# Audio tower: DCT frames, rotary decay attention, table-sine feed-forward, output projection

A Trainium2 kernel in Tile, and a series of changes to it. Each change is traced through the code, then its result is given.

Each of 32 sequences passes through `attention` (DCT, layer norm, rotary softmax attention with decay, group norm, second layer norm), which leaves its transposed rows in `xT_d`. `ffn_round` then takes a ring of up to eight sequences, walks 32 units by 4 chunks in slots of 24, turns `xT` into table indices in `ix`, takes sines on ACT and accumulates them on PE against the `hot` tiles into `pa` banks. `output` projects the stored sums and adds the residual. Apart from a few constants, all work is first listed in `Plan` with declared reads and writes; `emit` derives predecessors from those lists and calls each op's function only after all its predecessors, using durations to choose among ready ops and to lend some DVE ops to ACT. Tiles of the feed-forward rotate through small index sets handed out by `place`, and `now` maps each index to its current tile.

## The inputs

The reference program's inputs, by name, type and shape:

~~~text
x: float32 [32, 160000]
L0_attn_W_Q: float32 [8, 512, 64]
L0_attn_W_K: float32 [8, 512, 64]
L0_attn_W_V: float32 [8, 512, 64]
L0_attn_W_G: float32 [512, 512]
L0_attn_W_O: float32 [512, 512]
L0_attn_gn_weight: float32 [512]
L0_attn_gn_bias: float32 [512]
L0_ffn_W: float32 [256, 512]
L0_ffn_B_param: float32 [256, 512]
L0_ffn_attn_cos: float32 [256, 512]
L0_ffn_attn_sin: float32 [256, 512]
L0_ffn_proj_cos_w: float32 [512, 256]
L0_ffn_proj_sin_w: float32 [512, 256]
~~~

## The kernel

This version passes the check below.

~~~python
import heapq
import math
from contextlib import ExitStack
import numpy as np
import concourse.bass as bass
import concourse.tile as tile
from concourse import mybir
from concourse._compat import with_exitstack
from concourse.masks import make_identity
F32 = mybir.dt.float32
I32 = mybir.dt.int32
I16 = mybir.dt.int16
AF = mybir.ActivationFunctionType
ALU = mybir.AluOpType
AX = mybir.AxisListType
PSUM = bass.MemoryType.PSUM
DRAM = bass.MemoryType.DRAM
P = 128
HOP = 512
H, DH = 8, 64
NF = 256
LUT = 4096
NC4 = HOP // P
EPS = 1e-5
SHARE = dict(rows=5.0, copy=2.5, norm=11.0, turn=0.7, rotary=4.2, scores=6.4, exps=1.5, head=3.5,
             pair=0.8, gate=3.5, silu=0.8, group=7.0, affine=5.0)
TIMES = dict(rows=3, copy=5, norm=2, turn=4, rotary=4, scores=4, exps=1, head=8, pair=4, gate=1,
             silu=1, group=1, affine=1)
WHOLE = sum(SHARE[k] * TIMES[k] for k in SHARE)
RING = 8
UNITS = 32
SLOT = 24
STARTS = (0, 2, 5, 7, 9, 10, 11, 12, 13, 14, 15, 16, 17, 18, 19, 20, 21, 22, 23, 24, 25, 26, 27, 28,
          29, 30, 31, 32, 33, 34, 35, 36)
FROM, TO, LEAD, NARROW = -900.0, -899.0, 8.0, 2
NT = 3
TWO_PI32 = float(np.float32(2.0 * np.pi))
ANG = TWO_PI32 / LUT
PI32 = TWO_PI32 / 2.0
TO_IDX = float(np.float32(LUT / (2.0 * np.pi)))
RSQRT_SEED = 0x5F3759DF
DMA_NS = 500.0
class Plan:
    WAIT = 300.0
    LAND = 2500.0
    OWN = 0.8
    def __init__(self):
        self.ops = []
        self.other = {}
    def add(self, key, eng, dur, fn, r=(), w=(), other=None):
        if other:
            self.other[len(self.ops)] = other
        self.ops.append((key, eng, dur, fn, tuple(r), tuple(w)))
    def named(self, name):
        return {x for o in self.ops for x in (*o[4], *o[5]) if x[0] == name}
    def lend(self, t, e, at, free, ready, coming):
        if ready["ACT"] or free["ACT"] > t or (coming["ACT"] and coming["ACT"][0][0] <= t):
            return None
        while coming["DVE"] and coming["DVE"][0][0] <= t:
            _, i = heapq.heappop(coming["DVE"])
            heapq.heappush(ready["DVE"], (self.ops[i][0], i))
        for o in sorted(ready["DVE"])[int(free["DVE"] <= t):]:
            if o[1] in self.other:
                start = max(free["ACT"], at[o[1]])
                if coming["ACT"] and coming["ACT"][0][0] < start + self.OWN * self.other[o[1]][0]:
                    continue
                ready["DVE"].remove(o)
                heapq.heapify(ready["DVE"])
                return o[1], start
        return None
    def emit(self):
        ops = self.ops
        after = [[] for _ in ops]
        count = [0] * len(ops)
        writer, readers = {}, {}
        for i, (_, _, _, _, r, w) in enumerate(ops):
            before = set()
            for x in r:
                if x in writer:
                    before.add(writer[x])
            for x in w:
                if x in writer:
                    before.add(writer[x])
                before.update(readers.get(x, ()))
            before.discard(i)
            for b in before:
                after[b].append(i)
            count[i] = len(before)
            for x in r:
                readers.setdefault(x, []).append(i)
            for x in w:
                writer[x] = i
                readers[x] = []
        at = [0.0] * len(ops)
        free, ready, coming = {}, {}, {}
        for _, eng, _, _, _, _ in ops:
            free.setdefault(eng, 0.0)
            ready.setdefault(eng, [])
            coming.setdefault(eng, [])
        for i, n in enumerate(count):
            if n == 0:
                heapq.heappush(coming[ops[i][1]], (0.0, i))
        left = len(ops)
        while left:
            best = None
            for e in free:
                if ready[e]:
                    t = free[e]
                elif coming[e]:
                    t = max(free[e], coming[e][0][0])
                else:
                    continue
                if best is None or t < best[0]:
                    best = (t, e)
            t, e = best
            lent = self.lend(t, e, at, free, ready, coming)
            if lent:
                i, t = lent
                e = "ACT"
                dur, fn = self.other[i]
            else:
                while coming[e] and coming[e][0][0] <= t:
                    _, i = heapq.heappop(coming[e])
                    heapq.heappush(ready[e], (ops[i][0], i))
                _, i = heapq.heappop(ready[e])
                _, _, dur, fn, _, _ = ops[i]
            fn()
            free[e] = t + dur
            end = t + dur + (self.LAND if e == "SP" else 0.0)
            left -= 1
            for j in after[i]:
                same = ops[j][1] == e and e != "SP"
                at[j] = max(at[j], end + (0.0 if same else self.WAIT))
                count[j] -= 1
                if count[j] == 0:
                    heapq.heappush(coming[ops[j][1]], (at[j], j))
        return max(free.values())
@with_exitstack
def tile_audio_tower(ctx: ExitStack, tc: tile.TileContext, t: dict, out: bass.AP):
    nc = tc.nc
    n_seq, S = t["frames"].shape[0], t["frames"].shape[3]
    STEP = (S - 1) // NT
    N = S - STEP * (NT - 1)
    assert STEP + 1 == N <= P
    ROW0 = [i * STEP for i in range(NT)]
    N_RING = 2
    N_X, N_IX, N_TRIG, N_HOT, N_PA = 2, 5, 2, 8, 4
    const = ctx.enter_context(tc.tile_pool(name="const", bufs=1))
    psum = ctx.enter_context(tc.tile_pool(name="psum", bufs=1, space=PSUM))
    dram = ctx.enter_context(tc.tile_pool(name="dram", bufs=1, space=DRAM))
    ident = const.tile([P, P], F32, name="ident")
    make_identity(nc, ident)
    xT_d = dram.tile([P, NC4, n_seq * S], F32, name="xT_d")
    sums_d = dram.tile([NF // UNITS, 2, n_seq, UNITS, S], F32, name="sums_d")
    f_d = dram.tile([NF // UNITS, P, 2, NC4, UNITS], F32, name="f_d")
    wv_d = dram.tile([NC4, P, HOP], F32, name="wv_d")
    h_d = dram.tile([n_seq, S, HOP], F32, name="h_d")
    class Buffers:
        def __init__(self, name, pool, psum):
            self.name = name
            self.n_ring = 0
            self.rows_of = [(name, "h", g) for g in range(H // 2)]
            self.probs = [(name, "prob", a) for a in range(H)]
            def sb(key, *shape):
                return pool.tile([P, *shape], F32, name=f"{name}_{key}")
            self.ring = [sb(f"ring{i}", HOP) for i in range(N_RING)]
            self.u = sb("u", NC4, S)
            self.dec = [
                self.u[:, 2 * i : 2 * i + 2, :].rearrange("p c s -> p (c s)")[
                    :, : STEP * (NT - 1) + S] for i in range(2)]
            self.qk = [self.u[:, 2 * i : 2 * i + 2, :] for i in range(2)]
            self.h = sb("h", NT, HOP)
            flat = self.h.rearrange("p i d -> p (i d)")
            self.v = flat.rearrange("p (g j d) -> p j g d", g=NC4, j=NT)
            self.yT = flat.rearrange("p (g s) -> p g s", g=NC4)[:, :, :S]
            self.xnT = sb("xnT", NC4, S)
            self.prob = sb("prob", H, NT, S)
            wide = self.prob.rearrange("p a b s -> p (a b s)")
            self.wide = wide
            self.table, self.turn = (
                wide[:, a * NT * S : a * NT * S + 4 * S].rearrange("p (i s) -> p i s", s=S)
                for a in (H - 4, H - 2))
            self.raw = wide[:, H * NT * S - 2 * S :].rearrange("p (i s) -> p i s", s=S)
            self.room = self.probs[:3]
            self.hres = wide[:, : NT * HOP].rearrange("p (i d) -> p i d", d=HOP)
            self.sqT = wide[:, : NC4 * S].rearrange("p (c s) -> p c s", s=S)
            k = NC4 * S
            self.rT = wide[:H, k : k + S]
            self.of_head = wide[:, k + S : k + S + NC4 * H].rearrange("p (c h) -> p c h", h=H)
            k += S + NC4 * H
            self.head_w = wide[:H, k : k + NC4 * P].rearrange("p (c d) -> p c d", d=P)
            self.mx = [sb(f"mx{i}", 2) for i in range(2)]
            for key in ("sm", "gv", "gr", "gu"):
                setattr(self, key, sb(key, NT, H))
            self.st = sb("st", NT, nc.vector.BN_STATS_DIM)
            self.mv = sb("mv", NT, 2)
            for key in ("lv", "lr", "lu"):
                setattr(self, key, sb(key, NT))
            self.W = psum.tile([P, 4, 512], F32, name=f"{name}_W")
        def k(self, key, *i):
            return (self.name, key, *i)
        def banks(self, *i):
            return [self.k("W", x) for x in i]
        def every(self, key, n):
            return [self.k(key, x) for x in range(n)]
        def load(self, plan, key, src, r=()):
            i = self.n_ring % N_RING
            self.n_ring += 1
            plan.add(key, "SP", DMA_NS, lambda: nc.sync.dma_start(self.ring[i], src), r,
                     (self.k("ring", i),))
            return i
    def copy(plan, key, eng, n, dst, src, r, w):
        if eng == "ACT":
            plan.add(key, eng, 220 + 0.833 * n, lambda: nc.scalar.copy(dst, src), r, w)
        else:
            plan.add(key, eng, 160 + 1.042 * n, lambda: nc.vector.tensor_copy(dst, src), r, w,
                     (220 + 0.833 * n, lambda: nc.scalar.copy(dst, src)))
    def rsqrt(plan, key, val, r, u, kv, kr, ku, early):
        def seed():
            nc.vector.tensor_scalar(
                u.bitcast(I32), val.bitcast(I32), 1, None, ALU.logical_shift_right
            )
            nc.vector.tensor_scalar(
                r.bitcast(I32), u.bitcast(I32), -1.0, float(RSQRT_SEED), ALU.mult, ALU.add
            )
        def newton():
            for _ in range(3):
                nc.vector.scalar_tensor_tensor(u, r, -0.5, r, ALU.mult, ALU.mult)
                nc.vector.tensor_tensor(u, u, val, ALU.mult)
                nc.vector.scalar_tensor_tensor(r, u, 1.5, r, ALU.add, ALU.mult)
        def patient():
            for _ in range(3):
                nc.gpsimd.tensor_tensor(u, r, r, ALU.mult)
                nc.gpsimd.tensor_tensor(u, u, val, ALU.mult)
                nc.gpsimd.tensor_scalar(u, u, -0.5, 1.5, ALU.mult, ALU.add)
                nc.gpsimd.tensor_tensor(r, r, u, ALU.mult)
        plan.add(key, "DVE", 400, seed, (kv,), (kr, ku))
        if early:
            plan.add(key, "DVE", 1600, newton, (kv,), (kr, ku))
        else:
            plan.add(key, "POOL", 13000, patient, (kv,), (kr, ku))
    def layernorm(plan, key, x, early):
        for i in range(NT):
            def stats(i=i):
                nc.vector.bn_stats(x.st[:N, i, :], x.h[:N, i, :])
                nc.vector.bn_aggr(x.mv[:N, i, :], x.st[:N, i, :])
            plan.add(key, "DVE", 850, stats, x.rows_of, (x.k("mv", i),))
        plan.add(
            key, "DVE", 200,
            lambda: nc.vector.tensor_scalar(x.lv[:N], x.mv[:N, :, 1], 1.0, EPS, ALU.mult, ALU.add),
            x.every("mv", NT), (x.k("lv"),),
        )
        rsqrt(plan, key, x.lv[:N], x.lr[:N], x.lu[:N], x.k("lv"), x.k("lr"), x.k("lu"),
              early)
        for i in range(NT):
            plan.add(
                key, "DVE", 490,
                lambda i=i: nc.vector.tensor_scalar(
                    x.h[:N, i, :], x.h[:N, i, :], x.mv[:N, i, 0:1], x.lr[:N, i : i + 1],
                    ALU.subtract, ALU.mult,
                ),
                (x.k("mv", i), x.k("lr")), x.rows_of,
            )
    def transposed(plan, key, x):
        for c in range(NC4):
            def go(c=c):
                for i in range(NT):
                    nc.tensor.transpose(
                        x.W[:, c, ROW0[i] : ROW0[i] + N], x.h[:N, i, c * P : (c + 1) * P],
                        ident[:N, :N],
                    )
            plan.add(key, "PE", 400, go, x.rows_of, x.banks(c))
    def rows(plan, key, x, lhsT, src, r, order=range(NT), src_r=(), banks=(0, 1, 2)):
        for c in range(NC4):
            k = x.load(plan, key, src[c], src_r)
            for to, i in zip(banks, order):
                plan.add(
                    key, "PE", 970,
                    lambda c=c, i=i, k=k, to=to: nc.tensor.matmul(
                        x.W[:N, to, :], lhsT[:, c, ROW0[i] : ROW0[i] + N], x.ring[k],
                        start=(c == 0), stop=(c == NC4 - 1)
                    ),
                    (*r, x.k("ring", k)), x.banks(to),
                )
    def columns(plan, key, x, bank, src):
        k = x.load(plan, key, src)
        w = x.ring[k].rearrange("p (c n) -> p c n", n=P)
        for c in range(NC4):
            plan.add(
                key, "PE", 600,
                lambda c=c: nc.tensor.matmul(x.W[:, bank, :S], w[:, c, :], x.xnT[:, c, :],
                                             start=(c == 0), stop=(c == NC4 - 1)),
                (x.k("xnT"), x.k("ring", k)), x.banks(bank),
            )
    def attention(plan, keys, sq, x, eng, swap_m=None):
        done = [0.0]
        def step(stage=None):
            if stage:
                done[0] += SHARE[stage]
            return keys(done[0] / WHOLE)
        def residual(key, load):
            for i in range(NT):
                f0 = 1 if i and not load else 0
                d, s = h_d[sq, ROW0[i] + f0 : ROW0[i] + N, :], x.h[f0:N, i, :]
                if load:
                    plan.add(key, "SP", DMA_NS, lambda d=d, s=s: nc.sync.dma_start(s, d),
                             (("h_d", sq),), x.rows_of)
                else:
                    plan.add(key, "SP", DMA_NS, lambda d=d, s=s: nc.sync.dma_start(d, s),
                             x.rows_of, (("h_d", sq),))
        hs, probs, room, us = x.rows_of, x.probs, x.room, x.every("u", 2)
        W3 = x.W[:N, :NT, :]
        plan.add(step(), "SP", DMA_NS, lambda: nc.sync.dma_start(x.u, t["frames"][sq]), (), us)
        rows(plan, step("rows"), x, x.u, t["dct"], us)
        copy(plan, step("copy"), eng, NT * HOP, x.h[:N], W3, x.banks(0, 1, 2), hs)
        residual(step(), False)
        layernorm(plan, step("norm"), x, swap_m is not None)
        transposed(plan, step("turn"), x)
        copy(plan, step("copy"), eng, NC4 * S, x.xnT, x.W[:, :, :S], x.banks(0, 1, 2, 3), (x.k("xnT"),))
        rows(plan, step("rows"), x, x.xnT, wv_d, (x.k("xnT"),), range(NT - 1, -1, -1),
             ("wv_d",))
        copy(plan, step("copy"), eng, NT * HOP, x.v[:N], W3.rearrange("n j (g d) -> n j g d", d=P),
             x.banks(0, 1, 2), hs)
        plan.add(step(), "POOL", 2000, lambda: nc.gpsimd.memset(x.v[0:1, : NT - 1], 0.0), (), hs)
        plan.add(step(), "SP", DMA_NS, lambda: nc.sync.dma_start(x.table, t["turn_qk"]),
                 (), probs[-4:-2])
        def rotary(g):
            key = step("rotary")
            qk, kq = x.qk[g % 2], x.k("u", g % 2)
            columns(plan, key, x, 0, t["wq"][g])
            columns(plan, key, x, 1, t["wk"][g])
            if swap_m is None:
                columns(plan, key, x, 2, t["wq_s"][g])
                columns(plan, key, x, 3, t["wk_s"][g])
            else:
                copy(plan, key, eng, 2 * S, x.raw, x.W[:, 0:2, :S], x.banks(0, 1), probs[-1:])
                for i in range(2):
                    plan.add(key, "PE", 600,
                             lambda i=i: nc.tensor.matmul(x.W[:, 2 + i, :S], swap_m, x.raw[:, i, :],
                                                          start=True, stop=True),
                             probs[-1:], x.banks(2 + i))
            plan.add(key, "DVE", 1500,
                     lambda: nc.vector.tensor_tensor(x.turn, x.W[:, :, :S], x.table, ALU.mult),
                     (*probs[-4:-2], *x.banks(0, 1, 2, 3)), probs[-2:])
            plan.add(key, "DVE", 870,
                     lambda: nc.vector.tensor_tensor(
                         qk, x.turn[:, 0:2], x.turn[:, 2:4], ALU.add),
                     probs[-2:], (kq,))
        def scores(g):
            key = step("scores")
            qk, kq = x.qk[g % 2], x.k("u", g % 2)
            for i in range(NT):
                b = (g * NT + i) % 2 * 2
                m, km = x.mx[(g * NT + i) % 2], x.k("mx", (g * NT + i) % 2)
                def go(i=i, b=b):
                    for a in range(2):
                        nc.tensor.matmul(
                            x.W[:N, b + a, :S], qk[a * DH : a * DH + DH, 0, ROW0[i] : ROW0[i] + N],
                            qk[a * DH : a * DH + DH, 1, :], start=True, stop=True)
                plan.add(key, "PE", 690, go, (kq,), x.banks(b, b + 1))
                plan.add(key, "DVE", 800,
                         lambda b=b, m=m: nc.vector.tensor_reduce(
                             m[:N], x.W[:N, b : b + 2, :S], AX.X, ALU.max),
                         x.banks(b, b + 1), (km,))
                plan.add(key, "DVE", 810,
                         lambda i=i, b=b, m=m: nc.vector.tensor_tensor(
                             x.prob[:N, 2 * g : 2 * g + 2, i, :], x.W[:N, b : b + 2, :S],
                             m[:N].unsqueeze(2).to_broadcast((N, 2, S)), ALU.subtract),
                         (km, *x.banks(b, b + 1)), probs[2 * g : 2 * g + 2])
        for half in range(2):
            for g in (2 * half, 2 * half + 1):
                rotary(g)
            for g in (2 * half, 2 * half + 1):
                scores(g)
        key = step("exps")
        for a0 in (0, H // 2):
            def exps(a0=a0):
                if eng == "DVE":
                    nc.scalar.activation(x.prob[:N, a0 : a0 + H // 2], x.prob[:N, a0 : a0 + H // 2],
                                         AF.Exp)
                for a in range(a0, a0 + H // 2):
                    for i in range(NT if eng == "ACT" else 0):
                        nc.scalar.activation(x.prob[:N, a, i, :], x.prob[:N, a, i, :], AF.Exp,
                                             accum_out=x.sm[:N, i, a : a + 1])
                if a0:
                    nc.scalar.activation(x.lu[:1, 0:1], x.lu[:1, 0:1], AF.Silu)
            plan.add(-1e9 if a0 else key, "ACT", 1400 + (7700 if eng == "ACT" else 3350), exps,
                     probs if not a0 else (),
                     [*probs[a0 : a0 + H // 2], x.k("sm", a0), x.k("lu")])
        if eng == "DVE":
            for a in range(0, H, 2):
                plan.add(step(), "DVE", 2080,
                         lambda a=a: nc.vector.tensor_reduce(
                             x.sm[:N, :, a : a + 2].rearrange("p i h -> p h i"),
                             x.prob[:N, a : a + 2], AX.X, ALU.add),
                         probs[a : a + 2], (x.k("sm", a // 4 * 4),))
        for hd in range(H):
            key = step("head")
            a, d = hd, hd % 2
            plan.add(key, "SP", DMA_NS,
                     lambda hd=hd, d=d: nc.sync.dma_start(x.dec[d], t["decay"][hd]),
                     (), (us[d],))
            for jj in range(NT):
                j = NT - 1 - jj
                def go(a=a, jj=jj, j=j):
                    for i in range(NT):
                        nc.tensor.transpose(
                            x.W[:N, jj, ROW0[i] : ROW0[i] + N],
                            x.prob[:N, a, i, ROW0[j] : ROW0[j] + N], ident[:N, :N],
                        )
                plan.add(key, "PE", 400, go, (probs[a],), x.banks(jj))
            def decayed(a=a, d=d):
                window = x.dec[d][:N].rearrange("p (a s) -> p a s", a=1)
                w3 = bass.AP(
                    tensor=window.tensor, offset=window.offset,
                    ap=[list(window.ap[0]), [STEP, NT], [1, S]],
                )
                nc.vector.tensor_tensor(x.prob[:N, a], x.W[:N, :NT, :S], w3, ALU.mult)
            plan.add(key, "DVE", 1150, decayed, (us[d], *x.banks(0, 1, 2)),
                     (probs[a],))
            if hd % 2 == 0:
                continue
            for jj in range(NT):
                def go(g=hd // 2, jj=jj):
                    for b in range(2):
                        nc.tensor.matmul(
                            x.W[b * DH : (b + 1) * DH, 3, :S],
                            x.v[:N, jj, g, b * DH : (b + 1) * DH],
                            x.prob[:N, 2 * g + b, jj, :], start=(jj == 0), stop=(jj == NT - 1))
                plan.add(key, "PE", 650, go, (*probs[hd - 1 : hd + 1], hs[hd // 2]), x.banks(3))
            plan.add(step("pair"), "DVE", 550,
                     lambda g=hd // 2: nc.vector.tensor_copy(x.yT[:, g, :], x.W[:, 3, :S]),
                     x.banks(3), (hs[hd // 2],))
        key = step("gate")
        for g in range(NC4):
            columns(plan, key, x, g, t["wg"][g])
        plan.add(step("silu"), "ACT", 1270,
                 lambda: nc.scalar.activation(x.u, x.W[:, :, :S], AF.Silu),
                 x.banks(0, 1, 2, 3), us)
        key = step("group")
        def tables():
            nc.sync.dma_start(x.of_head, t["of_head"])
            nc.sync.dma_start(x.head_w, t["head_w"])
        plan.add(key, "SP", 2 * DMA_NS, tables, (), (room[2],))
        if eng == "ACT":
            plan.add(key, "ACT", 1300,
                     lambda: nc.scalar.activation(x.sqT, x.yT, AF.Square), hs, room[:2])
        else:
            plan.add(key, "DVE", 1460,
                     lambda: nc.vector.tensor_tensor(x.sqT, x.yT, x.yT, ALU.mult), hs, room[:2])
        for i in range(NT):
            def sums(i=i):
                for c in range(NC4):
                    nc.tensor.matmul(x.W[:N, 0, i * H : (i + 1) * H],
                                     x.sqT[:, c, ROW0[i] : ROW0[i] + N], x.of_head[:, c, :],
                                     start=(c == 0), stop=(c == NC4 - 1))
            plan.add(key, "PE", 820, sums, room, x.banks(0))
        def variance():
            f = lambda tl: tl[:N].rearrange("p i h -> p (i h)")
            nc.vector.scalar_tensor_tensor(f(x.gv), f(x.sm), EPS, f(x.sm), ALU.mult, ALU.mult)
            nc.vector.scalar_tensor_tensor(
                f(x.gv), x.W[:N, 0, : NT * H], 1.0 / DH, f(x.gv), ALU.mult, ALU.add)
        plan.add(key, "DVE", 480, variance, (x.k("sm", 0), x.k("sm", 4), *x.banks(0)), (x.k("gv"),))
        rsqrt(plan, key, x.gv[:N], x.gr[:N], x.gu[:N], x.k("gv"), x.k("gr"), x.k("gu"),
              swap_m is not None)
        def factors():
            for i in range(NT):
                nc.tensor.transpose(x.W[:H, 1, ROW0[i] : ROW0[i] + N], x.gr[:N, i, :], ident[:N, :N])
        plan.add(step("turn"), "PE", 400, factors, (x.k("gr"),), x.banks(1))
        plan.add(step(), "DVE", 500,
                 lambda: nc.vector.tensor_copy(x.rT, x.W[:H, 1, :S]), x.banks(1), (room[1],))
        key = step("turn")
        for c in range(NC4):
            plan.add(key, "PE", 610,
                     lambda c=c: nc.tensor.matmul(x.W[:, c, :S], x.head_w[:, c, :], x.rT,
                                                  start=True, stop=True),
                     room[1:], x.banks(c))
        key = step("affine")
        plan.add(key, "DVE", 1460,
                 lambda: nc.vector.tensor_tensor(x.sqT, x.yT, x.W[:, :, :S], ALU.mult),
                 (*hs, *x.banks(0, 1, 2, 3)), room[:2])
        residual(step(), True)
        for c in range(NC4):
            plan.add(key, "DVE", 530,
                     lambda c=c: nc.vector.scalar_tensor_tensor(
                         x.u[:, c, :], x.sqT[:, c, :], gnb[:, c : c + 1], x.u[:, c, :],
                         ALU.add, ALU.mult),
                     room[:2], us)
        rows(plan, step("rows"), x, x.u, t["wo"], us)
        plan.add(step("copy"), "DVE", 1760,
                 lambda: nc.vector.tensor_tensor(x.h[:N], x.h[:N], W3, ALU.add),
                 x.banks(0, 1, 2), hs)
        residual(step(), False)
        layernorm(plan, step("norm"), x, swap_m is not None)
        transposed(plan, step("turn"), x)
        key = step("copy")
        copy(plan, key, eng, NC4 * S, x.u, x.W[:, :, :S], x.banks(0, 1, 2, 3), us)
        plan.add(key, "SP", DMA_NS,
                 lambda: nc.sync.dma_start(xT_d[:, :, sq * S : (sq + 1) * S], x.u),
                 us, (("xT_d", sq),))
    def output(plan, key, sq, x, second=False):
        room, hs, sums, us = x.room, x.rows_of, x.u, x.every("u", 2)
        hres, h, order = x.hres, x.h, (0, 1, 2)
        if second:
            wide = x.wide[:, 3 * NT * S : 3 * NT * S + 2 * NT * HOP]
            hres, h = (wide[:, i * NT * HOP : (i + 1) * NT * HOP].rearrange("p (i d) -> p i d", d=HOP)
                       for i in range(2))
            sums, us, room, hs, order = x.xnT, [x.k("xnT")], x.probs[3:5], x.probs[4:7], (3, 0, 1)
        plan.add(key, "SP", 1, lambda: None, (), us)
        for b in range(NF // UNITS):
            m, r0 = b * UNITS // P, b * UNITS % P
            plan.add(key, "SP", DMA_NS,
                     lambda m=m, r0=r0, b=b: nc.sync.dma_start(
                         sums[r0 : r0 + UNITS, 2 * m : 2 * m + 2, :],
                         sums_d[b, :, sq].rearrange("k n s -> n k s")),
                     (("sums_d", sq, b), *us), (x.k("sums", sq, b),))
        for i in range(NT):
            plan.add(
                key, "SP", DMA_NS,
                lambda i=i: nc.sync.dma_start(
                    hres[:N, i, :], h_d[sq, ROW0[i] : ROW0[i] + N, :]),
                (("h_d", sq),), room,
            )
        rows(plan, key, x, sums, t["proj"],
             (*us, *(x.k("sums", sq, b) for b in range(NF // UNITS))), banks=order)
        for j, n in ((0, 3),) if not second else ((0, 1), (1, 2)):
            plan.add(key, "ACT", 220 + 427 * n,
                     lambda j=j, n=n: nc.scalar.activation(
                         h[:N, j : j + n], x.W[:N, order[j] : order[j] + n, :], AF.Silu),
                     x.banks(*order[j : j + n]), hs)
        plan.add(key, "DVE", 1760,
                 lambda: nc.vector.tensor_tensor(h[:N], h[:N], hres[:N], ALU.add),
                 room, hs)
        for i in range(NT):
            f0 = 1 if i else 0
            plan.add(
                key, "SP", DMA_NS,
                lambda i=i, f0=f0: nc.sync.dma_start(
                    out[sq, ROW0[i] + f0 : ROW0[i] + N, :], h[f0:N, i, :]),
                hs, (("out", sq, i),),
            )
    pools = {}
    now = {}
    used = {}
    def new(name, i, shape, dt=F32, bufs=1, pool="work"):
        now[name, i] = pools[pool].tile(shape, dt, tag=name, name=name, bufs=bufs)
        return now[name, i]
    def place(name, bufs):
        used[name] = used.get(name, -1) + 1
        return used[name] % bufs
    def every(i):
        return [("ix", i, z) for z in range(SLOT)]
    def ffn_round(plan, k0, blk, ring):
        r, sq0 = len(ring), ring[0]
        n_banks = -(-r // 4)
        inside = [min(4, r - 4 * bk) for bk in range(n_banks)]
        spread = {1: 4, 2: 2, 3: 1, 4: 1}
        slots, room = [[]], SLOT
        for c in range(NC4):
            for n in range(UNITS):
                b0 = 0
                while b0 < r:
                    if not room:
                        slots.append([])
                        room = SLOT
                    nb = min(room, r - b0)
                    slots[-1].append((n, c, b0, nb, SLOT - room))
                    b0 += nb
                    room -= nb
        banks, hot, xs, fs = {}, {}, {}, {}
        key = k0
        for parts in slots:
            first, last = parts is slots[0], parts is slots[-1]
            L = sum(o[3] for o in parts)
            E = L * S
            for c in dict.fromkeys(o[1] for o in parts):
                if c not in xs:
                    y, fz = xs[c], fs[c] = place("xT", N_X), place("f", N_X)
                    plan.add(key - 10, "SP", DMA_NS,
                             lambda c=c, fz=fz: nc.sync.dma_start(
                                 new("f", fz, [P, 2, UNITS], bufs=N_X), f_d[blk, :, :, c, :]),
                             ("f_d",), (("f", fz),))
                    plan.add(key - 10, "SP", DMA_NS,
                             lambda c=c, y=y: nc.sync.dma_start(
                                 new("xT", y, [P, RING * S], bufs=N_X)[:, : r * S],
                                 xT_d[:, c, sq0 * S : (sq0 + r) * S]),
                             [("xT_d", sq) for sq in ring], (("xT", y),))
            for n, c in dict.fromkeys((o[0] // 4 * 4, o[1]) for o in parts):
                if (n, c) not in hot:
                    z = hot[n, c] = place("hot", N_HOT)
                    plan.add(key - 4, "SP", DMA_NS,
                             lambda n=n, c=c, z=z: nc.sync.dma_start(
                                 new("hot", z, [P, 4, 2, 32], bufs=N_HOT),
                                 t["hot"][:, c, blk * UNITS + n : blk * UNITS + n + 4]),
                             (), (("hot", z),))
            x = [place("ix", N_IX) for _ in range(2)]
            for n, c, b0, nb, at in parts:
                def index(x=x, n=n, b0=b0, nb=nb, at=at, y=xs[c], fz=fs[c]):
                    f = now["f", fz]
                    nc.vector.tensor_scalar(
                        ix[:, x[0], at * S : (at + nb) * S],
                        now["xT", y][:, b0 * S : (b0 + nb) * S],
                        f[:, 0, n : n + 1], f[:, 1, n : n + 1], ALU.mult, ALU.add)
                def index_act(x=x, n=n, b0=b0, nb=nb, at=at, y=xs[c], fz=fs[c]):
                    f = now["f", fz]
                    nc.scalar.activation(
                        ix[:, x[0], at * S : (at + nb) * S],
                        now["xT", y][:, b0 * S : (b0 + nb) * S], AF.Identity,
                        bias=f[:, 1, n : n + 1], scale=f[:, 0, n : n + 1])
                plan.add(key, "DVE", 276 + 0.521 * nb * S, index,
                         (("f", fs[c]), ("xT", xs[c])), (("ix", x[0], at),),
                         (220 + 0.833 * nb * S, index_act))
            def quarter(x=x, E=E):
                nc.vector.tensor_scalar(
                    ix[:, x[1], :E], ix[:, x[0], :E], float(LUT // 4), None, ALU.add)
            plan.add(key, "DVE", 170 + 0.26 * E, quarter, every(x[0]), every(x[1]))
            def mask(x=x, E=E):
                for i in ([slice(x[0], x[1] + 1)] if x[0] < x[1] else [slice(i, i + 1) for i in x]):
                    nc.vector.tensor_scalar(ix[:, i, :E], ix[:, i, :E], LUT - 1, LUT // 2,
                                            ALU.bitwise_and, ALU.bitwise_xor)
            plan.add(key, "DVE", 170 + 0.26 * 2 * E, mask, (), [*every(x[0]), *every(x[1])])
            for k in (1, 0):
                w = place("trig", N_TRIG)
                def sines(k=k, x=x, w=w, E=E):
                    tl = new("trig", w, [P, SLOT * S], bufs=N_TRIG)
                    nc.scalar.activation(tl[:, :E], ix[:, x[1 - k], :E], AF.Sin,
                                         bias=-PI32, scale=ANG)
                plan.add(key, "ACT", 104 + 0.8333 * E, sines, every(x[1 - k]), (("trig", w),))
                if first:
                    banks[k] = [place("pa", N_PA) for _ in range(n_banks)]
                def go(k=k, w=w, parts=parts, first=first):
                    if first:
                        for p in banks[k]:
                            new("pa", p, [P, 512], bufs=N_PA, pool="bank")
                    step = 4 if 1 in inside else 2
                    for blk4 in dict.fromkeys((n // step, c) for n, c, *_ in parts):
                        for bk, p in enumerate(banks[k]):
                            wide = spread[inside[bk]]
                            for n, c, b0, nb, at in parts:
                                if (n // step, c) != blk4:
                                    continue
                                for b in range(max(b0, 4 * bk), min(b0 + nb, 4 * bk + inside[bk])):
                                    g = b - 4 * bk + inside[bk] * (n % wide)
                                    s0 = (at + b - b0) * S
                                    nc.tensor.matmul(
                                        now["pa", p][g * 32 : g * 32 + 32, :S],
                                        now["hot", hot[n // 4 * 4, c]][:, n % 4, k, :],
                                        now["trig", w][:, s0 : s0 + S],
                                        start=(n < wide and c == 0),
                                        stop=(n >= UNITS - wide and c == NC4 - 1),
                                    )
                plan.add(key - 1, "PE", 150 * L, go,
                         (("trig", w), *(("hot", hot[o[0] // 4 * 4, o[1]]) for o in parts)),
                         [("pa", p) for p in banks[k]])
                key += L / SLOT
                if not last:
                    continue
                for bk, p in enumerate(banks[k]):
                    q, sq = inside[bk], sq0 + 4 * bk
                    plan.add(key, "DVE", 490,
                             lambda p=p, rows=32 * q * spread[q]: nc.vector.tensor_copy(
                                 new("part", 0, [P, S])[:rows], now["pa", p][:rows, :S]),
                             (("pa", p),), ("part",))
                    def store(k=k, q=q, sq=sq):
                        part, wide = now["part", 0], spread[q]
                        if wide == 1:
                            nc.sync.dma_start(
                                sums_d[blk, k, sq : sq + q].rearrange("q n s -> (q n) s"),
                                part[: q * 32])
                            return
                        for g in range(4):
                            b, u = g % q, g // q
                            nc.sync.dma_start(sums_d[blk, k, sq + b, u::wide],
                                              part[g * 32 + u : g * 32 + 32 : wide, :])
                    plan.add(key, "SP", DMA_NS * (4 if spread[q] > 1 else 1), store, ("part",),
                             [("sums_d", sq + b, blk) for b in range(q)])
    def load(key, *shape):
        tl = const.tile([P, *shape], F32, name=key)
        nc.sync.dma_start(tl, t[key])
        return tl
    gnb = load("gnb", NC4)
    def affine(plan, key, x):
        both = x.wide[:, : 2 * NC4 * NF]
        whole = x.wide[:, 2 * NC4 * NF : 3 * NC4 * NF].bitcast(I32)
        fs, fb = both[:, : NC4 * NF], both[:, NC4 * NF :]
        wf = x.xnT.rearrange("p c s -> p (c s)")[:, : NC4 * NF]
        probs = x.probs[:4]
        def fetch():
            for tl, key in ((fs, "fw"), (fb, "fb")):
                nc.sync.dma_start(tl.rearrange("p (c n) -> p c n", n=NF), t[key])
        plan.add(key, "SP", 2 * DMA_NS, fetch, (), probs)
        plan.add(key, "ACT", 1100, lambda: nc.scalar.activation(fs, fs, AF.Abs), (), probs)
        def go():
            nc.vector.tensor_scalar(fs, fs, 1.0, None, ALU.add)
            nc.vector.reciprocal(fs, fs)
            nc.vector.tensor_scalar(fs, fs, TO_IDX, None, ALU.mult)
            nc.vector.tensor_scalar(fb, fb, TO_IDX, None, ALU.mult)
            nc.vector.tensor_copy(whole, fb)
            nc.vector.tensor_copy(wf, whole)
            nc.vector.tensor_tensor(fb, fb, wf, ALU.subtract)
            nc.vector.tensor_scalar(whole, whole, LUT - 1, None, ALU.bitwise_and)
            nc.vector.tensor_copy(wf, whole)
            nc.vector.tensor_tensor(fb, fb, wf, ALU.add)
        plan.add(key, "DVE", 14000, go, (), [x.k("xnT"), *probs])
        def store():
            b4 = both.rearrange("p (k c n) -> p k c n", k=2, n=NF)
            for blk in range(NF // UNITS):
                nc.sync.dma_start(f_d[blk], b4[:, :, :, blk * UNITS : (blk + 1) * UNITS])
        plan.add(key, "SP", NF // UNITS * DMA_NS, store, probs, ("f_d",))
    def centre(plan, key, x):
        wide = x.wide
        w = wide[:, : NC4 * HOP].rearrange("p (c d) -> p c d", d=HOP)
        w3 = wide[:, : NC4 * HOP].rearrange("p (n e) -> p n e", e=DH)
        m = wide[:, NC4 * HOP : NC4 * HOP + NC4 * H]
        probs = x.room
        def fetch():
            for c in range(NC4):
                nc.sync.dma_start(w[:, c, :], t["wv"][c])
        plan.add(key, "SP", NC4 * DMA_NS, fetch, (), probs)
        def go():
            nc.vector.tensor_reduce(m, w3, AX.X, ALU.add)
            nc.vector.tensor_scalar(m, m, 1.0 / DH, None, ALU.mult)
            nc.vector.tensor_tensor(
                w3, w3, m.unsqueeze(2).to_broadcast((P, NC4 * H, DH)), ALU.subtract)
        plan.add(key, "DVE", 5000, go, (), probs)
        def store():
            for c in range(NC4):
                nc.sync.dma_start(wv_d[c], w[:, c, :])
        plan.add(key, "SP", NC4 * DMA_NS, store, probs, ("wv_d",))
    plan = Plan()
    swap_m = const.tile([P, P], F32, name="swap_m")
    for i in range(2):
        nc.vector.tensor_copy(swap_m[:, i::2], ident[:, 1 - i :: 2])
    inner = ExitStack()
    A = Buffers("a", const, psum)
    B = Buffers("b", inner.enter_context(tc.tile_pool(name="early", bufs=1)),
                inner.enter_context(tc.tile_pool(name="early_psum", bufs=1, space=PSUM)))
    affine(plan, -999.9, A)
    centre(plan, -999.93, B)
    attention(plan, lambda x: -1000.0 + x, 0, B, "ACT", swap_m)
    ix = None
    def swap():
        nonlocal ix
        inner.close()
        pools["work"] = ctx.enter_context(tc.tile_pool(name="work", bufs=1))
        pools["bank"] = ctx.enter_context(tc.tile_pool(name="bank", bufs=1, space=PSUM))
        ix = pools["work"].tile([P, N_IX, SLOT * S], I16, name="ix")
    plan.add(-99.0, "SP", 1, swap, (), [
        *plan.named("b"), *((z, y) for z in ("xT", "f") for y in range(N_X)), "part",
        *(("hot", z) for z in range(N_HOT)), *(z for i in range(N_IX) for z in every(i))])
    attention(plan, lambda x: FROM + (TO - FROM) * x, 1, A, "ACT", swap_m)
    life = NF // UNITS
    n_rounds = STARTS[-1] + life
    rings, key_of = [], [0.0]
    for rd in range(n_rounds):
        rings.append([q for q, st in enumerate(STARTS) if st <= rd < st + life])
        key_of.append(key_of[-1] + 2.0 * UNITS * NC4 * len(rings[-1]) / SLOT)
    times, p, k = [], 2, max(TO, 0.0)
    while p < n_seq:
        due = [(key_of[STARTS[q]] - LEAD - k) / (q - p + 1) for q in range(p, n_seq)]
        for _ in range(int(np.argmin(due)) + 1):
            times.append(k)
            k += min(due)
            p += 1
    times.append(k)
    events = []
    for rd in range(n_rounds):
        events.append((key_of[rd], 3, lambda rd=rd: ffn_round(plan, key_of[rd], rd % life, rings[rd])))
    shift = [0.0] * len(times)
    for q, st in enumerate(STARTS):
        b = int(q > 0 and STARTS[q - 1] == st)
        k = key_of[st + life] + 3 + b
        after = [i for i, y in enumerate(times[:-1]) if y >= k]
        if after:
            k = times[after[0]] + shift[after[0]]
            shift[after[0]] += 7.5
        events.append((k, 0, lambda k=k, q=q, second=b == 1 and not after: output(
            plan, k, q, A, second)))
    for i in range(len(times) - 1):
        k, e = times[i] + shift[i], times[i + 1]
        narrow = len(rings[int(np.searchsorted(key_of, k, "right")) - 1]) <= NARROW
        events.append((k, 1, lambda k=k, e=e, i=i, narrow=narrow: attention(
            plan, lambda x: k + (e - k) * x, 2 + i, A, "ACT" if narrow else "DVE")))
    for _, _, go in sorted(events, key=lambda y: y[:2]):
        go()
    with tc.manual_schedule():
        plan.emit()
def _constants(S):
    f = np.float32
    k = np.arange(HOP)[:, None].astype(np.float64)
    tt = np.arange(HOP)[None, :].astype(np.float64)
    d = np.cos(np.pi * (2.0 * tt + 1.0) * k / (2.0 * HOP))
    scale = np.full((HOP, 1), np.sqrt(2.0 / HOP))
    scale[0, 0] = np.sqrt(1.0 / HOP)
    dct = (scale * d).astype(f)
    c = {"dct": _rows(dct.T)}
    half = DH // 2
    sv = ((np.arange(0, DH, 2, dtype=f) + f(0.4 * DH)) / f(1.4 * DH)).astype(f)
    power = (np.arange(S, dtype=f) / f(512)).astype(f)
    zeta = np.power(sv[None, :].astype(np.float64), power[:, None]).astype(f)
    freq = (np.arange(half, dtype=f) / f(half)).astype(np.float64)
    inv_freq = (f(1.0) / np.power(10000.0, freq).astype(f)).astype(f)
    ang = (np.arange(S, dtype=f)[:, None] * inv_freq[None, :]).astype(np.float64)
    sin, cos = np.sin(ang).astype(f), np.cos(ang).astype(f)
    both = []
    for val in (cos, sin):
        for z in (zeta, (f(1.0) / zeta).astype(f)):
            both.append(np.tile(np.repeat(val * z, 2, axis=-1).T, (2, 1)))
    for b in both[2:]:
        b[0::2] *= f(-1.0)
    c["turn_qk"] = np.ascontiguousarray(np.stack(both, 1))
    lo, hi = f(math.log(1.0 / 32)), f(math.log(1.0 / 512))
    step = np.arange(H, dtype=f) / f(H - 1)
    lin = (lo * (f(1.0) - step) + hi * step).astype(f)
    lin[-1] = hi
    gam = (f(1.0) - np.exp(lin.astype(np.float64)).astype(f)).astype(f)
    off = (S - 1) // NT * (NT - 1)
    dist = np.abs(np.arange(P)[:, None] + off - np.arange(off + S)[None, :])
    dec = np.power(gam.astype(np.float64)[:, None, None], dist[None].astype(np.float64))
    c["decay"] = dec.astype(f)
    d = np.arange(HOP)
    c["of_head"] = np.zeros((P, NC4, H), f)
    c["of_head"][d % P, d // P, d // DH] = 1.0
    return c
def _features(w):
    return np.ascontiguousarray(w.reshape(-1, P, w.shape[-1]).transpose(1, 0, 2))
def _rows(w):
    return np.ascontiguousarray(w.reshape(-1, P, w.shape[-1]))
def _columns(w):
    return np.ascontiguousarray(
        w.reshape(NC4, P, NC4, P).transpose(2, 1, 0, 3)
    ).reshape(NC4, P, HOP)
def _layout(x, W_Q, W_K, W_V, W_G, W_O, gn_weight, gn_bias, W, B_param, attn_cos, attn_sin, pc, psn):
    nb, length = x.shape
    pad = HOP - length % HOP
    S = (length + pad) // HOP
    fr = np.pad(x, ((0, 0), (0, pad))).reshape(nb, S, NC4, P)
    a = {"frames": np.ascontiguousarray(fr.transpose(0, 3, 2, 1))}
    def heads(w):
        return w.transpose(1, 0, 2).reshape(HOP, H * DH)
    a["wq"], a["wk"], a["wg"] = _columns(heads(W_Q)), _columns(heads(W_K)), _columns(W_G)
    a["wq_s"], a["wk_s"] = (
        _columns(heads(w).reshape(HOP, -1, 2)[:, :, ::-1].reshape(HOP, -1)) for w in (W_Q, W_K))
    a["wv"], a["wo"] = _rows(heads(W_V)), _rows(W_O)
    a["head_w"] = np.zeros((H, NC4, P), np.float32)
    d = np.arange(HOP)
    a["head_w"][d // DH, d // P, d % P] = gn_weight
    a["gnb"] = np.ascontiguousarray(gn_bias.reshape(NC4, P).T)
    a["fw"], a["fb"] = _features(W.T), _features(B_param.T)
    n = np.arange(NF)
    att = np.stack([_features(attn_cos.T), _features(attn_sin.T)], 2)
    hot = np.zeros((P, NC4, NF, 2, 32), np.float32)
    hot[:, :, n, :, n % 32] = att.transpose(3, 0, 1, 2)
    a["hot"] = hot
    pr = np.stack([pc.T.reshape(-1, P, HOP), psn.T.reshape(-1, P, HOP)], 1)
    a["proj"] = np.ascontiguousarray(pr.reshape(-1, P, HOP))
    a.update(_constants(S))
    return a, S
_ARGS = [
    "x", "L0_attn_W_Q", "L0_attn_W_K", "L0_attn_W_V", "L0_attn_W_G", "L0_attn_W_O",
    "L0_attn_gn_weight", "L0_attn_gn_bias", "L0_ffn_W", "L0_ffn_B_param",
    "L0_ffn_attn_cos", "L0_ffn_attn_sin", "L0_ffn_proj_cos_w", "L0_ffn_proj_sin_w",
]
def kernel(**inputs):
    import concourse.bacc as bacc
    from concourse.bass_utils import run_bass_kernel_spmd
    arrays, S = _layout(*(np.asarray(inputs[k]) for k in _ARGS))
    nb = np.asarray(inputs["x"]).shape[0]
    nc = bacc.Bacc("TRN2", target_bir_lowering=False, num_devices=1,
                   dynamic_dma_scratch_size=1024)
    aps = {
        k: nc.dram_tensor(f"in_{k}", a.shape, mybir.dt.from_np(a.dtype), kind="ExternalInput").ap()
        for k, a in arrays.items()
    }
    out = nc.dram_tensor("out", (nb, S, HOP), F32, kind="ExternalOutput").ap()
    with tile.TileContext(nc) as tc:
        tile_audio_tower(tc, aps, out)
    r = run_bass_kernel_spmd(nc, [{f"in_{k}": a for k, a in arrays.items()}], core_ids=[0])
    return r.results[0]["out"]
~~~

## The check

Each version is built for the chip and then run in the instruction-level simulator with its race detector on. The run must end, and the outputs must be finite and agree with the reference within bounds. A version can fail by a data race (a PSUM bank conflict among them), a semaphore race, a deadlock, NaN or inf, wrong values, a read of memory that it has not written, or a refusal by the build. The simulator fills memory that was never written with NaN and refuses most reads of bytes that still belong to an earlier tile. Tile gives a tile its slot at its first write; tiles of one tag take their slots in the order in which the code first writes them, while other ready work may be reordered; a deadlock over slots is found when the kernel is built.

## Change 1, to the kernel above

~~~diff
--- before.py
+++ after.py
@@ -144,7 +144,7 @@
     assert STEP + 1 == N <= P
     ROW0 = [i * STEP for i in range(NT)]
     N_RING = 2
-    N_X, N_IX, N_TRIG, N_HOT, N_PA = 2, 5, 2, 8, 4
+    N_X, N_IX, N_TRIG, N_HOT, N_PA = 2, 5, 2, 4, 4
     const = ctx.enter_context(tc.tile_pool(name="const", bufs=1))
     psum = ctx.enter_context(tc.tile_pool(name="psum", bufs=1, space=PSUM))
     dram = ctx.enter_context(tc.tile_pool(name="dram", bufs=1, space=DRAM))
@@ -613,12 +613,12 @@
             def quarter(x=x, E=E):
                 nc.vector.tensor_scalar(
                     ix[:, x[1], :E], ix[:, x[0], :E], float(LUT // 4), None, ALU.add)
-            plan.add(key, "DVE", 170 + 0.26 * E, quarter, every(x[0]), every(x[1]))
+            plan.add(key, "DVE", 165 + 0.26 * E, quarter, every(x[0]), every(x[1]))
             def mask(x=x, E=E):
                 for i in ([slice(x[0], x[1] + 1)] if x[0] < x[1] else [slice(i, i + 1) for i in x]):
                     nc.vector.tensor_scalar(ix[:, i, :E], ix[:, i, :E], LUT - 1, LUT // 2,
                                             ALU.bitwise_and, ALU.bitwise_xor)
-            plan.add(key, "DVE", 170 + 0.26 * 2 * E, mask, (), [*every(x[0]), *every(x[1])])
+            plan.add(key, "DVE", 165 + 0.26 * 2 * E, mask, (), [*every(x[0]), *every(x[1])])
             for k in (1, 0):
                 w = place("trig", N_TRIG)
                 def sines(k=k, x=x, w=w, E=E):
@@ -658,8 +658,8 @@
                 for bk, p in enumerate(banks[k]):
                     q, sq = inside[bk], sq0 + 4 * bk
                     plan.add(key, "DVE", 490,
-                             lambda p=p, rows=32 * q * spread[q]: nc.vector.tensor_copy(
-                                 new("part", 0, [P, S])[:rows], now["pa", p][:rows, :S]),
+                             lambda p=p: nc.vector.tensor_copy(
+                                 new("part", 0, [P, S]), now["pa", p][:, :S]),
                              (("pa", p),), ("part",))
                     def store(k=k, q=q, sq=sq):
                         part, wide = now["part", 0], spread[q]
~~~

The change cuts `N_HOT` from 8 to 4, lowers two duration estimates from 170 to 165, and makes the copy into `part` cover all 128 partitions instead of `rows`. Two things are to be checked: whether every partition of `now["pa", p][:, :S]` has been written in each round before that copy, and whether every `hot` tile a slot's matmuls use is still held under its index when they are emitted.

`go` writes `now["pa", p][g * 32 : g * 32 + 32, :S]` with `g = b - 4 * bk + inside[bk] * (n % wide)`. In rounds 0 to 4 the ring holds one or two sequences, `spread` is 4 or 2, and `g` takes 0 to 3, which is all 128 partitions. In round 5 `STARTS` puts sequences 0, 1 and 2 in the ring: `inside` is `[3]`, `wide` is 1, and `g` stops at 2.

Only partitions 0 to 95 of that round's `pa` tile are written, yet the copy into `part` reads 0 to 127. Partitions 96 to 127 still belong to an earlier round's `pa` tile, so the simulator refuses the read. On a chip that read alone is harmless, because `store` keeps `part[: q * 32]`, 96 rows.

The `hot` tiles hold a second fault. With one sequence the first slot needs six groups, and four indices repeat 0 and 1 before `go`. Those matmuls read loaded but wrong tiles, which shows only when outputs are compared, so the refused read comes first.

Verdict: it reads memory that it has not written, or goes out of bounds.

Result: the version read memory that it had not written, or went out of bounds.

~~~text
RuntimeError: Attempt to read data for psum tensor pa_5194 (id: 13) accessed memory that's potentially conflicting with
  - pa_3300 (line 546, id: 9)
~~~

## Change 2, to the kernel above

~~~diff
--- before.py
+++ after.py
@@ -30,8 +30,10 @@
 RING = 8
 UNITS = 32
 SLOT = 24
-STARTS = (0, 2, 5, 7, 9, 10, 11, 12, 13, 14, 15, 16, 17, 18, 19, 20, 21, 22, 23, 24, 25, 26, 27, 28,
-          29, 30, 31, 32, 33, 34, 35, 36)
+HALF = SLOT // 2
+STARTS = (0, 2, 4, *range(6, 35))
+AFF = -999.8
+SLACK, PATIENT, QUICK = 800.0, 18000, (2, 32)
 FROM, TO, LEAD, NARROW = -900.0, -899.0, 8.0, 2
 NT = 3
 TWO_PI32 = float(np.float32(2.0 * np.pi))
@@ -47,9 +49,12 @@
     def __init__(self):
         self.ops = []
         self.other = {}
+        self.wait = []
+        self.slack = self.WAIT
     def add(self, key, eng, dur, fn, r=(), w=(), other=None):
         if other:
             self.other[len(self.ops)] = other
+        self.wait.append(self.slack)
         self.ops.append((key, eng, dur, fn, tuple(r), tuple(w)))
     def named(self, name):
         return {x for o in self.ops for x in (*o[4], *o[5]) if x[0] == name}
@@ -59,8 +64,10 @@
         while coming["DVE"] and coming["DVE"][0][0] <= t:
             _, i = heapq.heappop(coming["DVE"])
             heapq.heappush(ready["DVE"], (self.ops[i][0], i))
-        for o in sorted(ready["DVE"])[int(free["DVE"] <= t):]:
-            if o[1] in self.other:
+        held = sorted(ready["DVE"])[int(free["DVE"] <= t):]
+        for o in sorted((o for o in held if o[1] in self.other),
+                        key=lambda o: (self.other[o[1]][0] > self.ops[o[1]][2], o)):
+            if True:
                 start = max(free["ACT"], at[o[1]])
                 if coming["ACT"] and coming["ACT"][0][0] < start + self.OWN * self.other[o[1]][0]:
                     continue
~~~

The change replaces `STARTS` with an earlier, tighter schedule, makes `lend` prefer ops estimated no slower on ACT, and adds constants and a `wait` list. Two things are to be checked: whether each sequence's `attention` write of `xT_d` is still added to the plan before the first `ffn_round` reading it, and whether any op `lend` picks has all its predecessors emitted and leaves `ready["DVE"]` exactly once.

Sequences 0 and 1 are added before the events. For the rest, `k` advances by `min(due)`, so `times[q - 1]` never exceeds `key_of[STARTS[q]] - LEAD`, and attention of `q` starts one step before that. A ring of r adds 256·r/24 to `key_of`, which makes the smallest step 53.9 and the largest 85.3. `shift` adds 7.5 per output; while attention remains, outputs lie at least 85.3 apart, so a step takes at most two, 15 in all. Each attention event therefore sorts below its first `ffn_round`, and `("xT_d", sq)` has its writer when that round's load is added. The ring peaks at 8, equal to `RING`.

`held` comes from `sorted(ready["DVE"])`. An op reaches `coming`, and then `ready`, only once its `count` is 0, so all its predecessors have been emitted. The new sort only reorders candidates. The chosen one leaves through `ready["DVE"].remove(o)`, and `emit` calls its ACT form and lowers `left` once. `self.wait` only collects numbers; `emit` still adds `self.WAIT`.

Verdict: it passes the check.

Result: the version passed the check.

## Change 3, to the kernel above

~~~diff
--- before.py
+++ after.py
@@ -144,7 +144,7 @@
     assert STEP + 1 == N <= P
     ROW0 = [i * STEP for i in range(NT)]
     N_RING = 2
-    N_X, N_IX, N_TRIG, N_HOT, N_PA = 2, 5, 2, 8, 4
+    N_X, N_IX, N_TRIG, N_HOT, N_PA = 2, 5, 2, 4, 4
     const = ctx.enter_context(tc.tile_pool(name="const", bufs=1))
     psum = ctx.enter_context(tc.tile_pool(name="psum", bufs=1, space=PSUM))
     dram = ctx.enter_context(tc.tile_pool(name="dram", bufs=1, space=DRAM))
~~~

The change reduces `N_HOT`, the number of buffers that the `hot` tiles rotate through, from 8 to 4. Two things are to be checked: whether the distinct `hot` groups one slot's `parts` need never exceed the buffers available, at every ring size, and whether each `now["hot", ...]` lookup in `go` returns the tile loaded for that `n` and `c` when the matmul is emitted.

A slot holds 24 pairs of a unit and a sequence, and a `hot` tile covers four values of `n` for one `c`. With two sequences in the ring a slot spans 12 values of `n`, three groups; larger rings need at most three. In rounds 0 and 1 `STARTS` leaves only sequence 0 in the ring, so the first slot spans `n` 0 to 23 of chunk 0: six groups for four buffers. `place("hot", N_HOT)` hands out 0, 1, 2, 3, 0, 1.

All six loads are added before `go`. The loads for `n` = 16 and 20 follow those for 0 and 4 as later writers of `("hot", 0)` and `("hot", 1)`, and `go` follows the last writers. For `n` = 0, `now["hot", hot[n // 4 * 4, c]][:, n % 4, k, :]` then returns unit 16's coefficients, nonzero only in column 16. Its sines are added to row 16, and row 0 receives nothing from this chunk.

In this slot units 0 to 7 lose a chunk and units 16 to 23 gain a foreign one. The sums stored for sequence 0 are wrong, and its projected output with them.

Verdict: it gives wrong values.

Result: the version gave wrong values.

~~~text
output 0 (32, 313, 512): relative error 2.096e-02 (under 2e-2 is asked for); farthest at (0, 95, 251): 147.37887573242188 for 197.1260223388672
~~~
